# Layer norm, latent-KV attention and routed mixture of experts with residual additions

A Trainium2 kernel in raw Bass, and a series of changes to it. Each change is traced through the code, then its result is given.

The kernel normalises all tokens, runs attention in two halves of `NU // 2` units, and runs the routed experts between the halves. Many matrix operands are kept as float16 high and low parts: the scalar engine writes the high part, and the vector engine or Pool subtracts it to obtain the low part. The prologue folds the key and value projections in `bank[6]`, converts the expert weights through `wstage`, `w16` and `wblk` into `wsplit`, and transposes the tokens into `xTh` and `xTl` through banks 0 to 3. Several buffers share bytes: `wstage` and `wblk` lie in `stk`, `w16` lies in `split`, and `zero` and the parameter loads lie in `prob`. Each engine runs its own instruction stream, and only the named semaphores order the streams against each other.

## The inputs

The reference program's inputs, by name, type and shape:

~~~text
L0_attn_x: float32 [32, 256, 128]
L0_attn_Wq: float32 [256, 128]
L0_attn_Wkv_down: float32 [64, 128]
L0_attn_Wk_up: float32 [256, 64]
L0_attn_Wv_up: float32 [256, 64]
L0_attn_Wo: float32 [128, 256]
L0_ffn_wr: float32 [128]
L0_ffn_br: float32 []
L0_ffn_W1: float32 [8, 128, 512]
L0_ffn_b1: float32 [8, 512]
L0_ffn_W2: float32 [8, 512, 128]
L0_ffn_b2: float32 [8, 128]
~~~

## The kernel

This version passes the check below. Parts that the changes do not touch are left out, as marked.

~~~python
from contextlib import ExitStack
import concourse.bass as bass
from concourse import mybir
P = 128
F32 = mybir.dt.float32
F16 = mybir.dt.float16
I32 = mybir.dt.int32
ALU = mybir.AluOpType
ACT = mybir.ActivationFunctionType
AX = mybir.AxisListType
WS = 16.0
EPS = 1e-5
def attention_moe_block(nc, x, wqT, wkvd, wkupT, wvupT, woT, wr, br, W1, b1, W2, b2, out):
    B, T, D = x.shape
    HD = 32
    NH = wqT.shape[1] // HD
    R = wkvd.shape[0]
    E, _, F = W1.shape
    NTOK = B * T
    NC = NTOK // P
    SB = 4 * P
    NSB = NTOK // SB
    HG = 4
    NG = NH // HG
    NU = NSB * NG
    UPI = 4
    NIT = NU // UPI
    FC = F // P
    NT = NC + E
    TPI = 8
    WE = 2 * F + 2 * F
    SCALE = float(HD) ** -0.5
# ... lines 33 to 36 left out
    xsort = nc.dram_tensor("xsort", (NT * P, D), F32).ap()
    ysort = nc.dram_tensor("ysort", (NT * P, D), F32).ap()
    wsplit = nc.dram_tensor("wsplit", (E, P, WE), F16).ap()
    with ExitStack() as ctx:
        def sb(name, shape, dt):
            return ctx.enter_context(nc.sbuf_tensor(name, shape, dt))
        def sem(name):
            return ctx.enter_context(nc.semaphore(name))
# ... lines 45 to 61 left out
        mT = sb("mT", [P, P], F16)
        wq_s = sb("wq_s", [D, 2, NH * HD], F16)
        wk_s = sb("wk_s", [D, 2, NH * HD], F16)
        wv_s = sb("wv_s", [D, 2, NH * HD], F16)
        wo_s = sb("wo_s", [P, 2, NG, D], F16)
        ident = sb("ident", [P, P], F32)
        ident16 = sb("ident16", [P, P], F16)
        ones = sb("ones", [P, P], F32)
        sel = sb("sel", [P, E, P], F16)
        b1s = sb("b1s", [P, F], F16)
        b2s = sb("b2s", [P, D], F16)
        pos = sb("pos", [P, NC], I32)
        texp = sb("texp", [P, 88], I32)
        stk_f = stk[:, :, :, :, :].rearrange("p a b c d -> p (a b c d)")
        wstage = stk_f[:, 0:8192].bitcast(F32).rearrange("p (a n) -> p a n", a=4)
        w16 = split[:, :, :, :].rearrange("p a b c -> p (a b c)").bitcast(F32).rearrange("p (a n) -> p a n", a=2)
        wout = stk_f[:, 8192:12288].rearrange("p (a n) -> p a n", a=2)
        wblk = stk_f[:, 8192:12288].rearrange("p (a b s n) -> p a b s n", a=2, b=8, s=2)
        stats = stk_f[:, 12288:12288 + 2 * NC * 6].bitcast(F32).rearrange("p (c s) -> p c s", s=6)
        lnb = stk_f[:, 13056:13056 + 2 * NC * 6].bitcast(F32).rearrange("p (s c) -> p s c", c=NC)
        prob_f = prob[:, :, :, :, :].rearrange("p a b c d -> p (a b c d)")
        zero = prob_f[:, 0:1024]
        wq_f, wkup_f, wvup_f = prob_f[:, 1024:1280], prob_f[0:R, 1280:1536], prob_f[0:R, 1536:1792]
        wkvd_f, wo_f = prob_f[0:R, 1792:1920], prob_f[:, 1920:2176]
        wr_f, br_f = prob_f[:, 2176:2304], prob_f[:, 2304:2305]
        b1_f, b2_f = prob_f[:, 2560:2560 + F], prob_f[:, 3072:3072 + D]
        padd_f = padd[:, :, :, :].rearrange("p a b c -> p (a b c)")
        prod = padd_f[:, 0:1024].rearrange("p (a c d) -> p a c d", a=2, c=4)
# ... lines 90 to 114 left out
        psum = ctx.enter_context(nc.psum_tensor("psum", [P, 8, 512], F32))
        bank = [psum[:, i, :] for i in range(8)]
        sp_small = sem("sp_small")
        sp_x = [sem(f"sp_x{i}") for i in range(4)]
        sp_zero = sem("sp_zero")
        sp_w = [sem(f"sp_w{i}") for i in range(4)]
        sp_ws = [sem(f"sp_ws{i}") for i in range(2)]
        sp_wf = sem("sp_wf")
        pool_const = sem("pool_const")
        pool_lo = sem("pool_lo")
        act_w = sem("act_w")
        act_cast = sem("act_cast")
        dve_set = sem("dve_set")
        pe_fold = sem("pe_fold")
        dve_ws = sem("dve_ws")
        dve_stat = sem("dve_stat")
        dve_stat2 = sem("dve_stat2")
        dve_ln = sem("dve_ln")
        act_sd = sem("act_sd")
        dve_keys = sem("dve_keys")
        act_xn = sem("act_xn")
        dve_xn = sem("dve_xn")
        pe_xT = sem("pe_xT")
        act_xTh = sem("act_xTh")
        dve_xTl = sem("dve_xTl")
        pool_prod = sem("pool_prod")
        dve_red = sem("dve_red")
        dve_rt = sem("dve_rt")
        pe_rank = sem("pe_rank")
        pe_q = sem("pe_q")
        pe_k = sem("pe_k")
        pe_v = sem("pe_v")
        act_qh = sem("act_qh")
        act_kh = sem("act_kh")
        dve_ql = sem("dve_ql")
        dve_kl = sem("dve_kl")
        act_v = sem("act_v")
        sp_stk = [sem(f"sp_stk{i}") for i in range(4)]
        pe_s = sem("pe_s")
        dve_max = sem("dve_max")
        dve_neg = sem("dve_neg")
        pe_mT = sem("pe_mT")
        act_mT = sem("act_mT")
        sp_mrow = sem("sp_mrow")
        pe_st = sem("pe_st")
        act_exp = sem("act_exp")
        pool_add = sem("pool_add")
        pe_pv = sem("pe_pv")
        act_ln = sem("act_ln")
        act_rinv = sem("act_rinv")
        dve_on = sem("dve_on")
        act_oh = sem("act_oh")
        dve_ol = sem("dve_ol")
        pe_wo = sem("pe_wo")
        dve_acc = sem("dve_acc")
        pool_scat = [sem(f"pool_scat{i}") for i in range(2)]
        sp_ld = [sem(f"sp_ld{i}") for i in range(2)]
        sp_st = [sem(f"sp_st{i}") for i in range(2)]
        pe_fT = sem("pe_fT")
        act_fTh = sem("act_fTh")
        dve_fTl = sem("dve_fTl")
        pe_h = sem("pe_h")
        act_hh = sem("act_hh")
        dve_hl = sem("dve_hl")
        pe_y = sem("pe_y")
        dve_y = sem("dve_y")
        pool_g = [sem(f"pool_g{i}") for i in range(2)]
        dve_out = sem("dve_out")
        sp_out = sem("sp_out")
        block = ctx.enter_context(nc.Block())
        def unit_of(it, k):
            return it * UPI + k
        @block.sync
        def _(sp):
            def load_x(q):
                rows = x_rows[q * NTOK // 4:(q + 1) * NTOK // 4, :]
                sp.dma_start(acc[:, q * NC // 4:(q + 1) * NC // 4, :],
                             rows.rearrange("(c p) d -> p c d", p=P)).then_inc(sp_x[q], 16)
            load_x(0)
            load_x(1)
            for dst, src in ((wq_f, wqT), (wkvd_f, wkvd), (wkup_f, wkupT), (wvup_f, wvupT),
                             (wo_f, woT), (b1_f[0:E], b1), (b1_f[32:32 + E], b1),
                             (b2_f[0:E], b2), (b2_f[32:32 + E], b2),
                             (wr_f, wr.partition_broadcast(P)), (br_f, br.partition_broadcast(P))):
                sp.dma_start(dst, src).then_inc(sp_small, 16)
            load_x(2)
            load_x(3)
            zrows = xsort.rearrange("(p n) d -> p (n d)", p=P)
            for e in range(E):
                if e >= 4:
                    sp.wait_ge(act_w, e - 3)
                sp.dma_start(wstage[:, e % 4, 0:F], W1[e]).then_inc(sp_w[e % 4], 16)
                sp.dma_start(wstage[:, e % 4, F:2 * F].rearrange("p (c d) -> p c d", c=FC),
                             W2[e].rearrange("(c p) d -> p c d", p=P)).then_inc(sp_w[e % 4], 16)
                if e == 3:
                    sp.wait_ge(dve_set, 1)
                    for i in range(NT * D // 1024):
                        sp.dma_start(zrows[:, i * 1024:(i + 1) * 1024], zero).then_inc(sp_zero, 16)
                if e >= 4:
                    sp.wait_ge(pool_lo, e - 3)
                    sp.dma_start(wsplit[e - 4], wout[:, e % 2, :]).then_inc(sp_ws[e % 2], 16)
            for e in range(E - 4, E):
                sp.wait_ge(pool_lo, e + 1)
                sp.dma_start(wsplit[e], wout[:, e % 2, :]).then_inc(sp_ws[e % 2], 16)
            def load_max(w, k):
                sp.wait_ge(act_mT, w + 1)
                for h in range(HG):
                    sp.dma_start(stk[96:97, k % 4, h, 1, :], mT[4 * h:4 * h + 4, :]).then_inc(sp_mrow, 16)
            def load_stack(v, k):
                def part(row, cols, src):
                    sp.dma_start(stk[row:row + 32, k % 4, :, cols, :].rearrange("r h k c -> r h (k c)"),
                                 split[:, k % 2, src, :].rearrange("p k c -> p (k c)")
                                 ).then_inc(sp_stk[k % 4], 16)
                sp.wait_ge(act_qh, v + 1)
                part(64, slice(1, 2), slice(1, 2))
                sp.wait_ge(act_kh, v + 1)
                part(64, slice(0, 1), slice(2, 3))
                sp.wait_ge(dve_ql, v + 1)
                part(32, slice(0, 2), slice(2, 4))
                sp.wait_ge(dve_kl, v + 1)
                part(0, slice(0, 2), slice(0, 2))
            def store_out(s, chunk, row):
                sp.wait_ge(dve_out, s + 1)
                sp.dma_start(out_rows[bass.ds(row, SB), :].rearrange("(c p) d -> p c d", p=P),
                             acc[:, bass.ds(chunk, 4), :]).then_inc(sp_out, 16)
            def load_weights(e, par, rounds):
                column = e * WE if isinstance(e, int) else sp.snap(e * WE)
                sp.wait_ge(pool_scat[par], 128 * rounds)
                sp.dma_start(wf[:, bass.ds(column, WE)], wsplit[bass.ds(e, 1)].squeeze(0)).then_inc(sp_wf, 16)
            def body(it, half, first, last):
                for k in range(UPI):
                    u = unit_of(it, k)
                    s = u - NU // 2 - 2
                    stores = half == 1 and not (first and k < 2)
                    if stores:
                        chunk, row = (s * 4, s * SB) if isinstance(s, int) else (sp.snap(s * 4), sp.snap(s * SB))
                    if not (last and k == 3):
                        load_max(u + 1, k + 1)
                    if not (last and k >= 1):
                        load_stack(u + 3, k + 3)
                    if stores:
                        store_out(s, chunk, row)
                    if half == 0 and k == 0 and not first:
                        load_weights(it * 2 - 1, 1, it)
                    if half == 0 and k == 2:
                        load_weights(it * 2, 0, it + 1)
            def attention(half):
                i0, i1 = half * NIT // 2, (half + 1) * NIT // 2
                for k in range(3):
                    if half == 1 and k == 1:
                        sp.wait_ge(pe_y, NT)
                        for par in range(2):
                            sp.wait_ge(sp_st[par], 16 * NT // 8)
                    load_stack(i0 * UPI + k, k)
                load_max(i0 * UPI, 0)
                body(i0, half, True, False)
                with sp.Fori(i0 + 1, i1 - 1) as it:
                    body(it, half, False, False)
                body(i1 - 1, half, False, True)
            sp.wait_ge(sp_ws[0], 8 * E)
            sp.wait_ge(sp_ws[1], 8 * E)
            sp.wait_ge(dve_rt, 1)
            attention(0)
            sp.wait_ge(pe_st, 8 * (NU // 2 - 2))
            for par in range(2):
                sp.wait_ge(pool_scat[par], 128 * NIT // 2)
            def load_group(row, par):
                sp.dma_start(xs[:, 4 * par:4 * par + 4, :],
                             xsort[bass.ds(row, 4 * P), :].rearrange("(c p) d -> p c d", p=P)
                             ).then_inc(sp_ld[par], 16)
            def store_group(row, par):
                sp.dma_start(ysort[bass.ds(row, 4 * P), :].rearrange("(c p) d -> p c d", p=P),
                             ys[:, 4 * par:4 * par + 4, :]).then_inc(sp_st[par], 16)
            load_group(0, 0)
            load_group(4 * P, 1)
            load_weights(E - 1, 1, NIT // 2)
            with sp.Fori(0, NT // TPI - 1) as it:
                for par in range(2):
                    row, row2 = sp.snap(it * (8 * P) + 4 * P * par), sp.snap(it * (8 * P) + 4 * P * (par + 2))
                    sp.wait_ge(pe_fT, it * 8 + 4 * par + 4)
                    load_group(row2, par)
                    sp.wait_ge(dve_y, it * 8 + 4 * par + 4)
                    store_group(row, par)
            for par in range(2):
                sp.wait_ge(dve_y, NT - 4 + 4 * par)
                store_group((NT - 8 + 4 * par) * P, par)
            attention(1)
            for s in (NSB - 2, NSB - 1):
                store_out(s, s * 4, s * SB)
            sp.wait_ge(sp_out, 16 * NSB)
        @block.gpsimd
        def _(pool):
            c = [0]
            def step(ins):
                c[0] += 1
                ins.then_inc(pool_const, 1)
                pool.wait_ge(pool_const, c[0])
# ... lines 312 to 319 left out
            for base in (0, -32):
                step(nc.gpsimd.affine_select(out=sel[:], in_=sel[:], compare_op=ALU.not_equal, fill=WS,
                                             base=base, pattern=[[-1, E], [0, P]], channel_multiplier=1))
            step(nc.gpsimd.iota(iota_ei, pattern=[[1, E]], base=0, channel_multiplier=0))
# ... lines 324 to 326 left out
            wr4 = wr_f.unsqueeze(1).broadcast_to([P, 4, D])
            pool.wait_ge(sp_small, 16 * 11)
            for e in range(E):
                for s in (2 * e, 2 * e + 1):
# ... lines 331 to 334 left out
                    nc.gpsimd.tensor_tensor(prod[:, s % 2], xn_all[:, s * 4:s * 4 + 4, :], wr4,
                                            ALU.mult).then_inc(pool_prod, 1)
                pool.wait_ge(act_w, e + 1)
                nc.gpsimd.tensor_tensor(wblk[:, e % 2, :, 1, :], w16[:, e % 2, :].rearrange("p (b n) -> p b n", b=8),
                                        wblk[:, e % 2, :, 0, :], ALU.subtract).then_inc(pool_lo, 1)
            for u in range(NU):
                if u == 0:
                    pool.wait_ge(dve_rt, 2)
                    pool.wait_ge(sp_zero, 16 * (NT * D // 1024))
                if u == NU // 2:
                    for par in range(2):
                        pool.wait_ge(sp_st[par], 16 * NT // 8)
                for n in range(8):
                    bb, h = n // 4, n % 4
# ... lines 349 to 351 left out
                    nc.gpsimd.tensor_tensor(padd[:, bb, h], prob[:, bb, h, 0, :], prob[:, bb, h, 1, :],
                                            ALU.add).then_inc(pool_add, 1)
                    if n % 2 == 1 and u < NU // 2:
                        j = 4 * u + n // 2
                        g = j // 8
                        if j % 8 == 0 and g >= 2:
                            pool.wait_ge(pool_scat[g % 2], 128 * (g // 2))
                        nc.gpsimd.indirect_dma_start(
                            out=xsort, out_offset=bass.IndirectOffsetOnAxis(ap=pos[:, j:j + 1], axis=0),
                            in_=xn_all[:, j, :], in_offset=None).then_inc(pool_scat[g % 2], 16)
                    if n % 2 == 1 and u >= NU // 2:
                        s, i = u - NU // 2, n // 2
                        if s >= 2 and i == 0:
                            pool.wait_ge(dve_out, s - 1)
                        j = 4 * s + i
                        nc.gpsimd.indirect_dma_start(
                            out=yg[:, s % 2, i, :], out_offset=None, in_=ysort,
                            in_offset=bass.IndirectOffsetOnAxis(ap=pos[:, j:j + 1], axis=0)
                        ).then_inc(pool_g[s % 2], 16)
        @block.scalar
        def _(act):
            n = [0]
            def cast(dst, src, scale):
                n[0] += 1
                nc.scalar.activation(dst, src, ACT.Copy, scale=scale).then_inc(act_cast, 1)
            def norm(s):
                for i in range(3):
                    ch = s * 4 + i
                    ins = nc.scalar.activation(xn_all[:, ch, :], acc[:, ch, :], ACT.Identity,
                                               scale=lnb[:, 3, ch:ch + 1], bias=lnb[:, 4, ch:ch + 1])
                ins.then_inc(act_xn, 1)
            def evac(s):
                act.wait_ge(pe_xT, s + 1)
                nc.scalar.activation(xTh[:, s * SB:(s + 1) * SB], bank[s % 4], ACT.Copy).then_inc(act_xTh, 1)
            def expert_weights(e):
                act.wait_ge(sp_w[e % 4], 32 * (e // 4 + 1))
                if e >= 2:
                    act.wait_ge(pool_lo, e - 1)
                    act.wait_ge(sp_ws[e % 2], 16 * (e // 2))
                nc.scalar.activation(wblk[:, e % 2, :, 0, :], wstage[:, e % 4, :].rearrange("p (b n) -> p b n", b=8),
                                     ACT.Copy, scale=WS)
                nc.scalar.activation(w16[:, e % 2, :], wstage[:, e % 4, :], ACT.Copy, scale=WS).then_inc(act_w, 1)
            for q in range(4):
                act.wait_ge(dve_ln, 2 * q + 1)
                cols = slice(q * NC // 4, (q + 1) * NC // 4)
                nc.scalar.activation(lnb[:, 2, cols], lnb[:, 1, cols], ACT.Sqrt).then_inc(act_sd, 1)
                act.wait_ge(dve_ln, 2 * q + 2)
# ... lines 399 to 404 left out
                if q == 0:
                    act.wait_ge(sp_small, 16 * 11)
                    act.wait_ge(dve_set, 2)
                    cast(wq_s[:, 0, :], wq_f, WS)
                    cast(wo_s[:, 0, :, :].rearrange("p g d -> p (g d)"), wo_f, WS)
                    cast(b1s[0:E, :], b1_f[0:E, :], 1.0)
                    cast(b1s[32:32 + E, :], b1_f[32:32 + E, :], 1.0)
                    cast(b2s[0:E, :], b2_f[0:E, :], WS)
                    cast(b2s[32:32 + E, :], b2_f[32:32 + E, :], WS)
                    act.wait_ge(pe_fold, 1)
                    cast(wk_s[:, 0, :], bank[6][:, 0:256], WS)
                    cast(wv_s[:, 0, :], bank[6][:, 256:512], WS)
            evac(NSB - 2)
            evac(NSB - 1)
            nc.scalar.preload_act_table_set("natural_log_exp_and_others")
            def q_high(v, k):
                act.wait_ge(pe_q, v + 1)
                if not isinstance(v, int) or v >= 2:
                    j = (k + 2) % 4
                    act.wait_ge(sp_stk[j], (v - 2 - j) * 16 + 64)
                nc.scalar.activation(split[:, k % 2, 1, :], bank[6], ACT.Copy,
                                     scale=1.0 / WS).then_inc(act_qh, 1)
            def k_high(v, k):
                act.wait_ge(pe_k, v + 1)
                nc.scalar.activation(split[:, k % 2, 2, :], bank[7], ACT.Copy,
                                     scale=1.0 / WS).then_inc(act_kh, 1)
            def v_copy(v, k):
                act.wait_ge(pe_v, v + 1)
                if not isinstance(v, int) or v >= 4:
                    act.wait_ge(pe_pv, v * 2 - 4 - 2 * (k % 2))
                nc.scalar.activation(vt[:, (k // 2) % 2, 2 * (k % 2):2 * (k % 2) + 2, :].rearrange("p a c -> p (a c)"),
                                     bank[6], ACT.Copy, scale=1.0 / WS).then_inc(act_v, 1)
            def exp(u, n, first):
                act.wait_ge(pe_st, 8 * u + n + 1)
                bb, h = n // 4, n % 4
                if h == 0 and not first:
                    act.wait_ge(pe_pv, 2 * (u - 1) + bb + 1)
                nc.scalar.activation(prob[:, bb, h, :, :].rearrange("p a c -> p (a c)"), bank[2 + n % 2],
                                     ACT.Exp, scale=SCALE).then_inc(act_exp, 1)
# ... lines 444 to 452 left out
            def o_high(b, k, bb, s):
                act.wait_ge(dve_on, b + 1)
                if not isinstance(s, int) or s >= 2:
                    act.wait_ge(pe_wo, s - 1)
                nc.scalar.activation(oTh[:, (k // 2) % 2, k % 2, bb * T:(bb + 1) * T], on[:, bb, :],
                                     ACT.Copy).then_inc(act_oh, 1)
            def max_T(w):
                act.wait_ge(pe_mT, w + 1)
                if not isinstance(w, int) or w > 0:
                    act.wait_ge(sp_mrow, 64 * w)
                nc.scalar.activation(mT[0:16, :], bank[7][:, 0:64].bitcast(F16)[0:16, :],
                                     ACT.Copy).then_inc(act_mT, 1)
            def body(it, first, last):
                for k in range(UPI):
                    u = unit_of(it, k)
                    f = first and k == 0
                    qk = not (last and k >= 1)
                    nxt = not (last and k == 3)
                    sb_prev = it * 2 + (k + 1) // 2 - 1
                    exp(u, 0, f)
                    if nxt:
                        max_T(u + 1)
                    exp(u, 1, f)
                    if qk:
                        q_high(u + 3, k + 3)
                    if not f:
                        recip(u * 2 - 2, 0)
                    exp(u, 2, f)
                    if qk:
                        k_high(u + 3, k + 3)
                    exp(u, 3, f)
                    if not f:
                        o_high(u * 2 - 2, k + 3, 0, sb_prev)
                    exp(u, 4, f)
                    if not f:
                        recip(u * 2 - 1, 1)
                    exp(u, 5, f)
                    if nxt:
                        v_copy(u + 1, k + 1)
                    exp(u, 6, f)
                    if not f:
                        o_high(u * 2 - 1, k + 3, 1, sb_prev)
                    exp(u, 7, f)
            def attention(half):
                i0, i1 = half * NIT // 2, (half + 1) * NIT // 2
                if half == 0:
                    act.wait_ge(pool_lo, E)
                for k in range(3):
                    q_high(i0 * UPI + k, k)
                    k_high(i0 * UPI + k, k)
                v_copy(i0 * UPI, 0)
                max_T(i0 * UPI)
                if half == 0:
                    act.wait_ge(sp_zero, 16 * (NT * D // 1024))
                body(i0, True, False)
                with act.Fori(i0 + 1, i1 - 1) as it:
                    body(it, False, False)
                body(i1 - 1, False, True)
                u = i1 * UPI
                for bb in range(2):
                    recip(2 * u - 2 + bb, bb)
                    o_high(2 * u - 2 + bb, 3, bb, u // 2 - 1)
            attention(0)
            def tok_high(t, k):
                act.wait_ge(pe_fT, t + 1)
                if not isinstance(t, int) or t >= 4:
                    act.wait_ge(pe_h, t - 3)
                nc.scalar.activation(fTh[:, k, :], bank[k % 2][:, 0:P], ACT.Copy).then_inc(act_fTh, 1)
            def hid_high(t, k):
                act.wait_ge(pe_h, t + 1)
                if not isinstance(t, int) or t >= 4:
                    act.wait_ge(pe_y, t - 3)
                nc.scalar.activation(hh[:, k, :], bank[4 + k], ACT.Relu).then_inc(act_hh, 1)
            def tiles(it, last):
                for k in range(TPI):
                    t = it * TPI + k
                    if not (last and k >= TPI - 2):
                        tok_high(t + 2, (k + 2) % 4)
                    hid_high(t, k % 4)
            tok_high(0, 0)
            tok_high(1, 1)
            tiles(0, False)
            with act.Fori(1, NT // TPI - 1) as it:
                tiles(it, False)
            tiles(NT // TPI - 1, True)
            attention(1)
        @block.vector
        def _(dve):
            V = nc.vector
            V.memset(zero, 0.0).then_inc(dve_set, 1)
            V.memset(b1s[:], 0.0)
            V.memset(negm[:], 0.0)
            V.memset(b2s[:], 0.0).then_inc(dve_set, 1)
            c = [0]
            def step(ins):
                c[0] += 1
                ins.then_inc(dve_keys, 1)
                dve.wait_ge(dve_keys, c[0])
# ... lines 551 to 577 left out
            def norm(s):
                ch = s * 4 + 3
                V.tensor_scalar(xn_all[:, ch, :], acc[:, ch, :], lnb[:, 3, ch:ch + 1], lnb[:, 4, ch:ch + 1],
                                ALU.mult, ALU.add).then_inc(dve_xn, 1)
            def low_T(s):
                dve.wait_ge(act_xTh, s + 1)
                cols = slice(s * SB, (s + 1) * SB)
                V.tensor_tensor(xTl[:, cols], bank[s % 4], xTh[:, cols], ALU.subtract).then_inc(dve_xTl, 1)
                dve.wait_ge(pool_prod, s + 1)
                V.reduce_sum(keys[:, s * 4:s * 4 + 4], prod[:, s % 2], AX.X).then_inc(dve_red, 1)
            statistics(0)
            variance(0)
            for q in range(4):
# ... lines 591 to 597 left out
                for s in range(max(4 * q - 3, 0), 4 * q + 1):
                    low_T(s)
            for s in range(NSB - 3, NSB):
                low_T(s)
            dve.wait_ge(act_cast, 6)
            def low(dst, src, high, scale):
                V.scalar_tensor_tensor(dst, src, scale, high, ALU.mult, ALU.subtract).then_inc(dve_ws, 1)
# ... lines 605 to 612 left out
            dve.wait_ge(pool_const, 12)
            dve.wait_ge(dve_red, NSB)
            step(V.tensor_scalar(keys, keys, br_f, None, ALU.add))
            step(V.tensor_copy(ki, keys))
# ... lines 617 to 625 left out
            def ranks():
# ... lines 627 to 650 left out
                step(V.tensor_copy(texp[:], tsum))
                dve.wait_ge(sp_ws[0], 8 * E)
                dve.wait_ge(sp_ws[1], 8 * E)
                dve.wait_ge(act_xTh, NSB)
                V.memset(stk[96:97, :, :, 0, :], 1.0).then_inc(dve_rt, 1)
            def low_part(v, k, done, high, idx_h, idx_l, b):
                dve.wait_ge(high, v + 1)
                V.scalar_tensor_tensor(split[:, k % 2, idx_l, :], bank[b], 1.0 / WS,
                                       split[:, k % 2, idx_h, :], ALU.mult, ALU.subtract
                                       ).then_inc(done, 1)
            def q_low(v, k):
                low_part(v, k, dve_ql, act_qh, 1, 3, 6)
            def k_low(v, k):
                low_part(v, k, dve_kl, act_kh, 2, 0, 7)
# ... lines 665 to 683 left out
            def o_low(b, k, bb):
                dve.wait_ge(act_oh, b + 1)
                dst = (slice(None), (k // 2) % 2, k % 2, slice(bb * T, (bb + 1) * T))
                V.tensor_tensor(oTl[dst], on[:, bb, :], oTh[dst], ALU.subtract).then_inc(dve_ol, 1)
            def residual(s):
                dve.wait_ge(pe_wo, s + 1)
                a4 = acc[:, bass.ds(s * 4, 4), :]
                V.scalar_tensor_tensor(a4, bank[7].rearrange("p (c d) -> p c d", c=4), 1.0 / WS, a4,
                                       ALU.mult, ALU.add).then_inc(dve_acc, 1)
            def expert_sum(s, par):
# ... lines 694 to 696 left out
                V.scalar_tensor_tensor(a4, yg[:, par, :, :], 1.0 / (WS * WS), a4, ALU.mult, ALU.add
                                       ).then_inc(dve_out, 1)
            def body(it, half, first, last):
                for k in range(UPI):
                    u = unit_of(it, k)
                    f = first and k == 0
                    qk = not (last and k >= 1)
                    ahead = not (last and k >= 2)
                    if not (last and k == 3):
                        neg_max(u + 1, k + 1)
                    for n in range(8):
                        if ahead:
                            row_max(u + 2, n, k + 2)
                        if n == 2 and qk:
                            q_low(u + 3, k + 3)
                        if n == 2 and not f:
                            normalise(u * 2 - 2, 0)
                        if n == 3 and qk:
                            k_low(u + 3, k + 3)
                        if n == 4 and not f:
                            o_low(u * 2 - 2, k + 3, 0)
                        if n == 5 and not f:
                            normalise(u * 2 - 1, 1)
                        if n == 6 and half == 1 and not f and not (last and k == 3):
                            expert_sum(u - NU // 2 - 1, (k + 1) % 2)
                        if n == 7 and not f:
                            o_low(u * 2 - 1, k + 3, 1)
                        if n == 7 and k % 2 == 1 and not (first and k == 1):
                            residual(it * 2 + k // 2 - 1)
            def attention(half):
                i0, i1 = half * NIT // 2, (half + 1) * NIT // 2
                u = i0 * UPI
                for k in range(3):
                    q_low(u + k, k)
                    k_low(u + k, k)
                if half == 0:
                    ranks()
                if half == 1:
                    for par in range(2):
                        dve.wait_ge(sp_st[par], 16 * NT // 8)
                    V.memset(stk[96:97, :, :, 0, :], 1.0).then_inc(dve_rt, 1)
                for n in range(8):
                    row_max(u, n, 0)
                neg_max(u, 0)
                for n in range(8):
                    row_max(u + 1, n, 1)
                body(i0, half, True, False)
                with dve.Fori(i0 + 1, i1 - 1) as it:
                    body(it, half, False, False)
                body(i1 - 1, half, False, True)
                u = i1 * UPI
                for bb in range(2):
                    normalise(2 * u - 2 + bb, bb)
                    o_low(2 * u - 2 + bb, 3, bb)
                residual(u // 2 - 1)
            attention(0)
            def tok_low(t, k):
                dve.wait_ge(act_fTh, t + 1)
                V.tensor_tensor(fTl[:, k, :], bank[k % 2][:, 0:P], fTh[:, k, :], ALU.subtract
                                ).then_inc(dve_fTl, 1)
            def hid_low(t, k):
                dve.wait_ge(act_hh, t + 1)
                V.scalar_tensor_tensor(hl[:, k, :], bank[4 + k], 0.0, hh[:, k, :], ALU.max, ALU.subtract
                                       ).then_inc(dve_hl, 1)
# ... lines 761 to 785 left out
        def _(pe):
            mm = nc.tensor.matmul
            pe.wait_ge(sp_small, 16 * 11)
            mm(bank[6][:, 0:256], wkvd_f, wkup_f, start=True, stop=True)
            mm(bank[6][:, 256:512], wkvd_f, wvup_f, start=True, stop=True).then_inc(pe_fold, 1)
            pe.wait_ge(pool_const, 4)
            for s in range(NSB):
                pe.wait_ge(act_xn, s + 1)
                pe.wait_ge(dve_xn, s + 1)
                if s >= 4:
                    pe.wait_ge(dve_xTl, s - 3)
                for i in range(4):
                    ins = nc.tensor.transpose(bank[s % 4][:, i * P:(i + 1) * P], xn_all[:, s * 4 + i, :], ident[:])
                ins.then_inc(pe_xT, 1)
            def split_mm(dst, lh, ll, rh, rl):
                mm(dst, lh, rh, start=True, stop=False)
                mm(dst, lh, rl, start=False, stop=False)
                return mm(dst, ll, rh, start=False, stop=True)
            def proj_q(v, sbv, k):
                cols, toks = slice(k % 2 * P, (k % 2 + 1) * P), bass.ds(sbv * SB, SB)
                split_mm(bank[6], wq_s[:, 0, cols], wq_s[:, 1, cols], xTh[:, toks], xTl[:, toks]
                         ).then_inc(pe_q, 1)
            def proj_k(v, sbv, k):
                cols, toks = slice(k % 2 * P, (k % 2 + 1) * P), bass.ds(sbv * SB, SB)
                split_mm(bank[7], wk_s[:, 0, cols], wk_s[:, 1, cols], xTh[:, toks], xTl[:, toks]
                         ).then_inc(pe_k, 1)
            def proj_v(v, sbv, k, qdone):
                pe.wait_ge(dve_ql, qdone)
                for i in range(2):
                    t = bass.ds(sbv * SB + (2 * (k % 2) + i) * P, P)
                    ins = split_mm(bank[6][:, i * 256:(i + 1) * 256], xTh[:, t], xTl[:, t],
                                   wv_s[:, 0, :], wv_s[:, 1, :])
                ins.then_inc(pe_v, 1)
            def scores(w, n, k, wslot_round):
# ... lines 820 to 866 left out
            def out_proj(s, sbp, kdone):
                pe.wait_ge(dve_kl, kdone)
                pe.wait_ge(dve_ol, 4 * s + 4)
                for tc in range(4):
                    t = slice(tc * P, (tc + 1) * P)
                    i = 0
                    for g in range(NG):
                        for o, w in ((oTh, 0), (oTl, 0), (oTh, 1)):
                            ins = mm(bank[7][:, t], o[:, sbp, g, t], wo_s[:, w, g, :], start=(i == 0), stop=(i == 5))
                            i += 1
                ins.then_inc(pe_wo, 1)
            def body(it, first, last):
                for k in range(UPI):
                    u = unit_of(it, k)
                    f = first and k == 0
                    qk = not (last and k >= 1)
                    ahead = not (last and k >= 2)
                    nxt = not (last and k == 3)
                    sbu = it * 2 + k // 2
                    kdone = u + 4 if qk else (it + 1) * UPI
                    for n in range(8):
                        if n == 0 and qk:
                            pe.wait_ge(act_v, u + 1)
                            proj_q(u + 3, it * 2 + (k + 3) // 2, k + 3)
                        if ahead:
                            scores(u + 2, n, k + 2, it + (k + 2) // 4)
                        scores_T(u, n, k)
                        if n == 0 and nxt:
                            transpose_max(u + 1, u + 3 if ahead else kdone, it * 2 + k // 2 - 1)
                        if n == 1 and not f:
                            values(u * 2 - 1, k + 3, 1, it * 2 + (k + 1) // 2 * 2)
                        if n == 2 and qk:
                            pe.wait_ge(act_mT, u + 2)
                            proj_k(u + 3, it * 2 + (k + 3) // 2, k + 3)
                        if n == 2 and not f:
                            sums(u * 2 - 1, 1)
                        if n == 4 and nxt:
                            proj_v(u + 1, it * 2 + (k + 1) // 2, k + 1, kdone)
                        if n == 5:
                            values(u * 2, k, 0, sbu * 2 + 1)
                        if n == 6 and k % 2 == 1 and not (first and k == 1):
                            out_proj(sbu - 1, (k // 2 + 1) % 2, kdone)
                        if n == 7:
                            sums(u * 2, 0)
            def attention(half):
                i0, i1 = half * NIT // 2, (half + 1) * NIT // 2
                u = i0 * UPI
                if half == 0:
                    pe.wait_ge(dve_ws, 6)
                    pe.wait_ge(dve_xTl, NSB)
                for k in range(3):
                    if u + k > 0:
                        pe.wait_ge(dve_ql, u + k)
                    proj_q(u + k, u // 2 + k // 2, k)
                    if u + k > 0:
                        pe.wait_ge(dve_kl, u + k)
                    proj_k(u + k, u // 2 + k // 2, k)
                proj_v(u, u // 2, 0, u + 3)
                if half == 0:
                    pe.wait_ge(dve_rt, 1)
                    ohf = oh.rearrange("p e c -> p (e c)")
                    mm(bank[4], upper, ohf, start=True, stop=True)
                    mm(bank[5], ones[:], ohf, start=True, stop=True).then_inc(pe_rank, 1)
                if half == 1:
                    pe.wait_ge(dve_y, NT)
                for n in range(8):
                    scores(u, n, 0, i0)
                transpose_max(u, u + 3, u // 2)
                for n in range(8):
                    scores(u + 1, n, 1, i0)
                pe.wait_ge(dve_rt, 2 + half)
                body(i0, True, False)
                with pe.Fori(i0 + 1, i1 - 1) as it:
                    body(it, False, False)
                body(i1 - 1, False, True)
                u = i1 * UPI
                values(2 * u - 1, 3, 1, u)
                sums(2 * u - 1, 1)
            attention(0)
            def expert_of(it):
                return nc.values_load_multi_w_load_instructions(
                    texp[0:1, bass.ds(it * TPI, 12)], engines=[mybir.EngineType.PE], min_val=0, max_val=E - 1,
                    skip_runtime_bounds_check_because="a count of 0 to 8 experts, limited to 7 on the chip")[1]
            def tok_T(t, k, rounds):
                if k % 4 == 0:
                    pe.wait_ge(sp_ld[k // 4], rounds * 16 + 16)
                nc.tensor.transpose(bank[k % 2][:, 0:P], xs[:, k, :], ident[:]).then_inc(pe_fT, 1)
            def hidden(t, k, e):
                pe.wait_ge(dve_fTl, t + 1)
                for fc in range(FC):
                    dst = bank[4 + k][:, fc * P:(fc + 1) * P]
                    mm(dst, b1s[:, fc * P:(fc + 1) * P], sel[:, bass.ds(e, 1), :].squeeze(1), start=True, stop=False)
                    hi = wf[:, bass.ds(e * WE + 2 * fc * P, P)]
                    lo = wf[:, bass.ds(e * WE + (2 * fc + 1) * P, P)]
# ... lines 961 to 964 left out
            def output(t, k, e):
                pe.wait_ge(dve_hl, t + 1)
                dst = bank[2 + k % 2]
                for fc in range(FC):
                    hi_lo = wf[:, bass.ds(e * WE + 2 * F + 2 * fc * P, 2 * P)]
                    hi = wf[:, bass.ds(e * WE + 2 * F + 2 * fc * P, P)]
                    f = slice(fc * P, (fc + 1) * P)
                    if fc < FC - 1:
                        mm(dst[:, 0:2 * D], hh[:, k, f], hi_lo, start=(fc == 0), stop=False)
                    mm(dst[:, 0:D], hl[:, k, f], hi, start=False, stop=False)
                mm(dst[:, 0:D], sel[:, bass.ds(e, 1), :].squeeze(1), b2s[:], start=False, stop=False)
                ins = mm(dst[:, 0:2 * D], hh[:, k, f], hi_lo, start=False, stop=True)
                ins.then_inc(pe_y, 1)
            def tiles(it, first, last):
# ... lines 979 to 989 left out
                if last:
                    output(NT - 1, 3, ex[TPI])
            pe.wait_ge(dve_max, 4 * NU)
            tok_T(0, 0, 0)
            tok_T(1, 1, 0)
            out_proj(NSB // 2 - 1, 1, NU // 2)
            pe.wait_ge(sp_wf, 16 * E)
            pe.wait_ge(dve_acc, NSB // 2)
            tiles(0, True, False)
            with pe.Fori(1, NT // TPI - 1) as it:
                tiles(it, False, False)
            tiles(NT // TPI - 1, False, True)
            attention(1)
            out_proj(NSB - 1, 1, NU)
def kernel(**inputs):
    import numpy as np
# ... lines 1006 to 1009 left out
    def by_dim(w):
        n = w.shape[1]
        w = w.reshape(heads // group, group, w.shape[0] // heads, n)
        return np.ascontiguousarray(w.transpose(3, 0, 2, 1).reshape(n, -1))
# ... lines 1014 to 1030 left out
    args = [nc.dram_tensor(n, v.shape, mybir.dt.from_np(v.dtype), kind="ExternalInput").ap()
            for n, v in arrays.items()]
    out = nc.dram_tensor("out", a["L0_attn_x"].shape, F32, kind="ExternalOutput").ap()
# ... lines 1034 to 1037 left out
~~~

## The check

Each version is built for the chip and then run in the instruction-level simulator with its race detector on. The run must end, and the outputs must be finite and agree with the reference within bounds. A version can fail by a data race (a PSUM bank conflict among them), a semaphore race, a deadlock, NaN or inf, wrong values, a read of memory that it has not written, or a refusal by the build. The simulator fills memory that was never written with NaN and refuses most reads of bytes that still belong to an earlier tile.

## Change 1, to the kernel above

~~~diff
--- before.py
+++ after.py
@@ -370,10 +370,21 @@
                         ).then_inc(pool_g[s % 2], 16)
         @block.scalar
         def _(act):
+            act.wait_ge(sp_small, 16 * 11)
             n = [0]
             def cast(dst, src, scale):
                 n[0] += 1
                 nc.scalar.activation(dst, src, ACT.Copy, scale=scale).then_inc(act_cast, 1)
+            act.wait_ge(dve_set, 2)
+            cast(wq_s[:, 0, :], wq_f, WS)
+            cast(wo_s[:, 0, :, :].rearrange("p g d -> p (g d)"), wo_f, WS)
+            cast(b1s[0:E, :], b1_f[0:E, :], 1.0)
+            cast(b1s[32:32 + E, :], b1_f[32:32 + E, :], 1.0)
+            cast(b2s[0:E, :], b2_f[0:E, :], WS)
+            cast(b2s[32:32 + E, :], b2_f[32:32 + E, :], WS)
+            act.wait_ge(pe_fold, 1)
+            cast(wk_s[:, 0, :], bank[6][:, 0:256], WS)
+            cast(wv_s[:, 0, :], bank[6][:, 256:512], WS)
             def norm(s):
                 for i in range(3):
                     ch = s * 4 + i
~~~

The scalar stream now waits on `sp_small`, `dve_set` and `pe_fold` and performs the eight `cast` calls at its start, while the same calls under `if q == 0` stay. Two things are to be checked: whether the vector engine's `act_cast` waits still place its `low` reads after the last write of each cast buffer, and whether `bank[6]` holds the folded products at every cast that reads it.

`low` is defined below the loop `for s in range(NSB - 3, NSB):`, so its calls come after every `low_T`. The last `low_T` executes `dve.wait_ge(act_xTh, s + 1)` with s = NSB - 1. That count comes from `evac(NSB - 1)`, which stands after the whole q loop and so after all sixteen casts. The Trainium skill's TensorE page calls ACT strict FIFO. `dve.wait_ge(act_cast, 6)` is now met by the first eight casts, yet the vector queue reaches it only when the repeated eight are done, so `low` reads final data.

The early waits end: `sp_small` gets 16 * 11 from loads that wait for nothing, `dve_set` gets 2 from leading memsets, and the fold matmuls need only `sp_small`. All four casts from `bank[6]` follow `act.wait_ge(pe_fold, 1)`. Transposes then write `bank[s % 4]`, banks 0 to 3. The tensor engine next writes `bank[6]` in `proj_q`, behind `pe.wait_ge(dve_ws, 6)`. `low` raises `dve_ws` after `evac(NSB - 1)`, so each cast reads the folded products.

Verdict: it passes the check.

Result: the version passed the check.

## Change 2, to the kernel above

~~~diff
--- before.py
+++ after.py
@@ -913,7 +913,7 @@
                 u = i0 * UPI
                 if half == 0:
                     pe.wait_ge(dve_ws, 6)
-                    pe.wait_ge(dve_xTl, NSB)
+                    pe.wait_ge(dve_xTl, 1)
                 for k in range(3):
                     if u + k > 0:
                         pe.wait_ge(dve_ql, u + k)
~~~

The tensor engine's wait before the first projections of `attention(0)` drops from `dve_xTl` at `NSB` to `dve_xTl` at 1. Two things are to be checked: whether every `xTh` and `xTl` column is written before `proj_q`, `proj_k` or `proj_v` reads it, and whether the last `evac` and `low_T` reads of banks 0 to 3 finish before the tensor engine writes those banks again.

`evac(s)` writes the `xTh` columns of block s and `low_T(s)` the `xTl` columns; the three projections read both. Directly above the changed line stands `pe.wait_ge(dve_ws, 6)`. `low` raises `dve_ws`, and it is defined and called after the loop that ends with `low_T(NSB - 1)`. The Trainium skill's TensorE page calls DVE strict FIFO, so the first `dve_ws` increment already follows all NSB subtractions into `xTl`. Each of those waited with `dve.wait_ge(act_xTh, s + 1)`, so all NSB evacuations are done too. When `dve_ws` is 6, `dve_xTl` is already NSB, and every column is written before a projection reads it.

The last reads of banks 0 to 3 belong to s = NSB - 4 to NSB - 1. `low_T(s)` reads `bank[s % 4]` in the very instruction that raises `dve_xTl`, after `evac(s)` has read it. All of these precede the first `low`. The tensor engine's later writes to those banks begin in `attention(0)`, behind the same `dve_ws` wait, so no read remains open.

Verdict: it passes the check.

Result: the version passed the check.

## Change 3, on top of change 2

~~~diff
--- before.py
+++ after.py
@@ -495,8 +495,6 @@
                     exp(u, 7, f)
             def attention(half):
                 i0, i1 = half * NIT // 2, (half + 1) * NIT // 2
-                if half == 0:
-                    act.wait_ge(pool_lo, E)
                 for k in range(3):
                     q_high(i0 * UPI + k, k)
                     k_high(i0 * UPI + k, k)
~~~

The scalar engine no longer waits for `pool_lo` to reach `E` before its first `q_high` and `k_high` of `attention(0)`. Two things are to be checked: whether Pool's last subtract has finished reading `w16` before any engine writes the `split` bytes it shares, and whether writes into `stk` over `wblk` stay ordered after the last accesses to `wblk` and the `wsplit` stores.

`w16` is `split` cut into two float32 halves, so `w16[:, 1, :]` is the memory of `split[:, 1, :, :]`. Pool reads that half in the subtract of expert 7, which raises `pool_lo` to 8. The scalar engine's last own wait on it, in `expert_weights(7)`, asks for `e - 1`, which is 6.

`q_high` also waits on `pe_q`. Behind that stand `dve_ws`, raised by `low`, and the last `low_T`, which waits for `pool_prod` at NSB. That product comes after the subtract of expert 6, so half 0 is free for `q_high(0, 0)`. It comes before the subtract of expert 7. `q_high(1, 1)` writes `split[:, 1, 1, :]`; its extra link, `dve_ql` at 1, comes from `q_low`, which precedes `ranks()` and its `sp_ws` waits. This write is not ordered after Pool's read of the same bytes.

`wblk` is `stk_f[:, 8192:12288]`. Stack loads on the sync queue and the memset in `ranks` both follow `sp_ws` at `8 * E` = 64, four stores per semaphore, each behind `pool_lo`. That place holds; the unordered write into `split` is a data race.

Verdict: it fails with a data race.

Result: the version failed with a data race.

~~~text
RaceCondition: Single-core race (core 0)
WRITE(split) without proper synchronization with prior op READ(split) which is Pool instruction #41, but this WRITE is only synchronized with Pool instructions through #40.
Prior Instruction I-770 :  PL TensorTensor wait:S[act_w]>=8 out=[dt.float16@stk_set+10368:[[16384, 128], [256, 8], [1, 128]]] in=[dt.float32@split_set+1024:[[2048, 128], [1, 1024]], dt.float16@stk_set+10240:[[16384, 128], [256, 8], [1, 128]]] op=AluOpType.subtract  update:S[pool_lo]++1
Current Instruction I-1900 : ACT Activation wait:S[pe_q]>=2 out=[dt.float16@split_set+2560:[[4096, 128], [1, 512]]] in=[dt.float32@psum_set+3072:[[4096, 128], [1, 512]], 0, 0.0625, 0] func=ActivationFunctionType.Copy  update:S[act_qh]++1
~~~

## Change 4, to the kernel above

~~~diff
--- before.py
+++ after.py
@@ -150,6 +150,7 @@
         dve_kl = sem("dve_kl")
         act_v = sem("act_v")
         sp_stk = [sem(f"sp_stk{i}") for i in range(4)]
+        sp_ones = sem("sp_ones")
         pe_s = sem("pe_s")
         dve_max = sem("dve_max")
         dve_neg = sem("dve_neg")
@@ -159,6 +160,7 @@
         pe_st = sem("pe_st")
         act_exp = sem("act_exp")
         pool_add = sem("pool_add")
+        dve_add = sem("dve_add")
         pe_pv = sem("pe_pv")
         act_ln = sem("act_ln")
         act_rinv = sem("act_rinv")
@@ -202,7 +204,7 @@
             zrows = xsort.rearrange("(p n) d -> p (n d)", p=P)
             for e in range(E):
                 if e >= 4:
-                    sp.wait_ge(act_w, e - 3)
+                    sp.wait_ge(pool_lo, e - 3)
                 sp.dma_start(wstage[:, e % 4, 0:F], W1[e]).then_inc(sp_w[e % 4], 16)
                 sp.dma_start(wstage[:, e % 4, F:2 * F].rearrange("p (c d) -> p c d", c=FC),
                              W2[e].rearrange("(c p) d -> p c d", p=P)).then_inc(sp_w[e % 4], 16)
~~~

The change declares semaphores `sp_ones` and `dve_add`, which nothing uses, and makes each `wstage` reload wait on `pool_lo` instead of `act_w`. Two things are to be checked: whether `pool_lo` at `e - 3` implies that both scalar reads of `wstage[:, e % 4]` have finished, and whether `pool_lo` can reach that count without any DMA the sync queue holds behind the wait.

`expert_weights` reads a `wstage` slot twice, once into `wblk` and once into `w16`; the second instruction raises `act_w`. The reload for expert e replaces expert e - 4. `pool_lo` reaches e - 3 through the subtract of expert e - 4, which follows `pool.wait_ge(act_w, e + 1)`, there equal to e - 3. The first read precedes the second on ACT, which the Trainium skill's TensorE page calls strict FIFO. Both reads are finished when the new wait passes.

With E = 8 the wait runs for e = 4 to 7 and asks for the subtracts of experts 0 to 3, whose loads are issued in iterations 0 to 3. Experts 2 and 3 also need `sp_ws[0]` and `sp_ws[1]` at 16; these come from the stores in iterations 4 and 5, ahead of the waits in iterations 6 and 7. The loads held back in iteration e serve `expert_weights(e)`, which itself executes `act.wait_ge(pool_lo, e - 1)`. Pool reaches e - 3 through the subtracts of experts 0 to e - 4, whose loads and `sp_ws` stores stand ahead of the wait, so the wait ends.

Verdict: it passes the check.

Result: the version passed the check.
